# A change to a kernel

A Trainium2 kernel in Tile for eight cores. Each change is traced through the code before it is run; then its result is given, and at the end why.

## The inputs

From the reference program:

~~~python
kernel_name = 'mk_seq_preln_d1_jaxref_r8_2ebc8a'
_drawn_inputs = setup_float32
def setup_float32(seed: int=0):
    np.random.seed(seed)
    _w = jnp.asarray
    def _L0_attn_setup():
        import jax, jax.numpy as jnp
        import numpy as np
        HIDDEN = 256
        N_HEADS = 16
        HEAD_DIM = HIDDEN // N_HEADS
        def rotate_half(x):
            x1, x2 = jnp.split(x, 2, axis=-1)
            return jnp.concatenate([-x2, x1], axis=-1)
        key = jax.random.key(0)
        k0, k1, k2, k3, k4 = jax.random.split(key, 5)
        B, S = (1, 256)
        scale = 1.0 / np.sqrt(HIDDEN)
        return {'hidden_states': jax.random.normal(k0, (B, S, HIDDEN), dtype=jnp.float32), 'Wq': jax.random.normal(k1, (HIDDEN, HIDDEN), dtype=jnp.float32) * scale, 'Wk': jax.random.normal(k2, (HIDDEN, HIDDEN), dtype=jnp.float32) * scale, 'Wv': jax.random.normal(k3, (HIDDEN, HIDDEN), dtype=jnp.float32) * scale, 'Wo': jax.random.normal(k4, (HIDDEN, HIDDEN), dtype=jnp.float32) * scale, 'gate': jnp.zeros((1, N_HEADS, 1, 1), dtype=jnp.float32)}
    _L0_attn_in = _L0_attn_setup()
    def _L0_ffn_setup():
        import jax, jax.numpy as jnp
        import numpy as np
        B, S, D, H = (4, 256, 256, 1024)
        def fwht(x):
            orig_shape = x.shape
            n = orig_shape[-1]
            x = x.reshape(-1, n)
            h = 1
            while h < n:
                xb = x.reshape(-1, n // (2 * h), 2, h)
                a = xb[:, :, 0, :]
                b = xb[:, :, 1, :]
                x = jnp.stack([a + b, a - b], axis=2).reshape(-1, n)
                h *= 2
            scale = jnp.asarray(1.0 / np.sqrt(n), dtype=x.dtype)
            return (x * scale).reshape(orig_shape)
        key = jax.random.key(0)
        kx, k1, k2, k3 = jax.random.split(key, 4)
        x = jax.random.normal(kx, (B, S, D), dtype=jnp.float32)
        W1 = jax.random.normal(k1, (H, D), dtype=jnp.float32) * (1.0 / np.sqrt(D))
        W2 = jax.random.normal(k2, (D, H), dtype=jnp.float32) * (1.0 / np.sqrt(H))
        W3 = jax.random.normal(k3, (H, D), dtype=jnp.float32) * (1.0 / np.sqrt(D))
        return {'x': x, 'W1': W1, 'W2': W2, 'W3': W3}
    _L0_ffn_in = _L0_ffn_setup()
    _d = {'L0_attn_hidden_states': _L0_attn_in['hidden_states'], 'L0_attn_Wq': _L0_attn_in['Wq'], 'L0_attn_Wk': _L0_attn_in['Wk'], 'L0_attn_Wv': _L0_attn_in['Wv'], 'L0_attn_Wo': _L0_attn_in['Wo'], 'L0_attn_gate': _L0_attn_in['gate'], 'L0_ffn_W1': _L0_ffn_in['W1'], 'L0_ffn_W2': _L0_ffn_in['W2'], 'L0_ffn_W3': _L0_ffn_in['W3']}
    _x0 = _d['L0_attn_hidden_states']
    _d['L0_attn_hidden_states'] = jax.random.normal(jax.random.fold_in(jax.random.key(0), 1), (4, 256, 256), dtype=_x0.dtype)
    del _x0
    return _d
def setup_float32(seed=0):
    import zlib
    import numpy as np
    out = dict(_drawn_inputs(seed))
    spreads = {'L0_attn_gate': (0.0, 2.0)}
    factors = {}
    for name, (base, spread) in spreads.items():
        noise = np.random.default_rng([zlib.crc32(name.encode()), seed]).standard_normal(out[name].shape)
        drawn = base * np.exp(spread * noise) if base else spread * noise
        out[name] = jnp.asarray(drawn.astype(out[name].dtype))
    for name, factor in factors.items():
        out[name] = (out[name] * factor).astype(out[name].dtype)
    return out
def setup_inputs():
    return {k: jnp.asarray(v).astype(jnp.bfloat16) for k, v in setup_float32(0).items()}
~~~

## The kernel

This version passes the check below.

~~~python
from contextlib import ExitStack
import numpy as np
import ml_dtypes
import concourse.bass as bass
from concourse import mybir
from concourse.libnrt import CoreAddress, get_dma_mask_from_physical
from concourse.replica_groups import logical_to_physical_core_id
BF = mybir.dt.bfloat16
F32 = mybir.dt.float32
ACT = mybir.ActivationFunctionType
ALU = mybir.AluOpType
AX = mybir.AxisListType
GROUPS = [list(range(8))]
Z_MAX = 1e30
EPS_HI = float(np.float32(256e-5).astype(ml_dtypes.bfloat16))
EPS_LO = 256e-5 - EPS_HI
def _to_rank0(arm):
    rank = arm.logical % 8
    phys = [logical_to_physical_core_id(arm.logical - rank + r, arm.node_id_4) for r in range(8)]
    masks = [get_dma_mask_from_physical(phys[r], phys[0]) for r in range(8)]
    return rank, CoreAddress.from_physical(phys[0]), masks
def input_shard_spec():
    eight = ("core_a", "core_b", "hbm")
    return {
        "L0_attn_hidden_states": (("core_a", "core_b"), None, None),
        "L0_ffn_W1": (eight, None),
        "L0_ffn_W3": (eight, None),
        "L0_ffn_W2": (eight, None),
    }
def _tables():
    had = np.array([[1.0]], dtype=np.float32)
    while had.shape[0] < 128:
        had = np.block([[had, had], [had, -had]])
    inv = 1.0 / 10000.0 ** (np.arange(0, 256, 2, dtype=np.float32) / 256)
    ang = inv[:, None] * np.arange(256, dtype=np.float32)[None, :]
    blk = (np.arange(128)[:, None] // 16 == np.arange(8)[None, :]).astype(np.float32)
    bf = ml_dtypes.bfloat16
    a = np.concatenate([np.eye(128, dtype=np.float32), blk], axis=1).astype(bf)
    cs = np.concatenate([np.cos(ang), np.sin(ang)], axis=1).astype(bf)
    cen = (np.eye(256, dtype=np.float32) - 1.0 / 256).reshape(2, 128, 256).transpose(1, 0, 2).reshape(128, 512)
    h8 = np.kron(had[:8, :8].T, np.eye(32, dtype=np.float32)).reshape(4, 2, 32, 256).transpose(0, 2, 1, 3).reshape(128, 512)
    return a, had.astype(bf), cs, cen.astype(bf), h8.astype(bf)
def kernel(tc, ins, outs):
    nc = tc.nc
    x = ins["L0_attn_hidden_states"]
    out = outs[0]
    t_a, t_h, t_cs, t_cen, t_h8 = _tables()
    d_a = nc.inline_tensor(t_a, name="tab_a")
    d_h = nc.inline_tensor(t_h, name="tab_h")
    d_h8 = nc.inline_tensor(t_h8, name="tab_h8")
    d_cen = nc.inline_tensor(t_cen, name="tab_cen")
    d_cs = nc.inline_tensor(t_cs, name="tab_cs")
    with (
        tc.sbuf_pool(name="sb", bufs=1) as sb,
        tc.sbuf_pool(name="wk", bufs=2) as wk,
        tc.psum_pool(name="ps", bufs=2) as ps,
        tc.psum_pool(name="ps1", bufs=1) as ps1,
        ExitStack() as left,
        ExitStack() as right,
    ):
        pid_pe = nc.tensor.partition_id()
        half_pe = pid_pe % 2
        off_pe = half_pe * 128
        pid_dv = nc.vector.partition_id()
        half_dv = pid_dv % 2
        off_dv = half_dv * 128
        off_po = (nc.gpsimd.partition_id() % 2) * 128
        xb = sb.tile([128, 2, 256], BF, name="xb")
        ta = sb.tile([128, 136], BF, name="ta")
        th = sb.tile([128, 128], BF, name="th")
        tcs = sb.tile([128, 512], BF, name="tcs")
        cen = sb.tile([128, 2, 256], BF, name="cen")
        wq = sb.tile([128, 2, 256], BF, name="wq")
        wk_ = sb.tile([128, 2, 256], BF, name="wk_")
        wv = sb.tile([128, 2, 256], BF, name="wv")
        wo = sb.tile([128, 2, 256], BF, name="wo")
        w1 = sb.tile([128, 256], BF, name="w1")
        w3 = sb.tile([128, 256], BF, name="w3")
        w2 = sb.tile([128, 2, 128], BF, name="w2")
        h8 = sb.tile([128, 2, 256], BF, name="h8")
        gt = sb.tile([128, 16], BF, name="gt")
        def wview(n):
            return ins[n][:, :].rearrange("(c p) i -> p c i", p=128)
        nc.sync.dma_start(out=xb[:], in_=x[0, :, :].rearrange("(c p) d -> p c d", p=128))
        nc.sync.dma_start(out=ta[:], in_=d_a[:, :])
        nc.scalar.dma_start(out=wk_[:], in_=wview("L0_attn_Wk"))
        nc.scalar.preload_act_table_set("natural_log_exp_and_others")
        nc.sync.dma_start(out=wq[:], in_=wview("L0_attn_Wq"))
        nc.sync.dma_start(out=gt[:], in_=ins["L0_attn_gate"][:, :, :, :].rearrange("a h b c -> a (h b c)").broadcast_to([128, 16]))
        nc.sync.dma_start(out=wv[:], in_=wview("L0_attn_Wv"))
        nc.gpsimd.dma_start(out=tcs[:], in_=d_cs[:, :])
        nc.gpsimd.dma_start(out=w1[:], in_=ins["L0_ffn_W1"][:, :])
        nc.gpsimd.dma_start(out=w3[:], in_=ins["L0_ffn_W3"][:, :])
        nc.sync.dma_start(out=w2[:].rearrange("p a b -> p (a b)"), in_=ins["L0_ffn_W2"][:, :].rearrange("d (v q) -> v d q", v=4))
        for c in range(2):
            nc.sync.dma_start(out=wo[:, c, :], in_=ins["L0_attn_Wo"][c * 128:(c + 1) * 128, :])
        nc.sync.dma_start(out=cen[:].rearrange("p a b -> p (a b)"), in_=d_cen[:, :])
        nc.sync.dma_start(out=th[:], in_=d_h[:, :])
        nc.sync.dma_start(out=h8[:].rearrange("p a b -> p (a b)"), in_=d_h8[:, :])
        ident = ta[:, 0:128]
        near = sb.tile([128, 3, 256], BF, name="near")
        far = sb.tile([128, 4, 256], BF, name="far")
        eps = sb.tile([128, 1], F32, name="eps")
        dyn = sb.tile([128, 512], BF, name="dyn")
        wqm = sb.tile([128, 2, 544], BF, name="wqm")
        va = sb.tile([128, 2, 16, 18], BF, name="va")
        junk = sb.tile([128, 512], BF, name="junk")
        one = sb.tile([128, 1], BF, name="one")
        avg = sb.tile([128, 128], BF, name="avg")
        epsm = sb.tile([128, 128], BF, name="epsm")
        xc = sb.tile([128, 2, 256], BF, name="xc")
        full = sb.tile([128, 128], BF, name="full")
        woc = sb.tile([128, 2, 256], BF, name="woc")
        woT = sb.tile([128, 2, 256], BF, name="woT")
        nc.vector.memset(junk[:], 0.0)
        nc.vector.memset(eps[:], 1e-5)
        nc.vector.memset(wqm[:], 0.0)
        nc.vector.memset(one[:], 1.0)
        nc.vector.memset(full[:], 1.0)
        nc.vector.memset(avg[:], 1.0 / 256)
        nc.vector.memset(epsm[:], 0.0)
        nc.vector.memset(epsm[0:1, :], EPS_HI)
        nc.vector.memset(epsm[32:33, :], EPS_LO)
        nc.vector.memset(dyn[0:1, bass.ds(off_dv, 1)], 0.0)
        nc.vector.memset(dyn[0:1, bass.ds(off_dv + 256, 1)], 0.0)
        nc.gpsimd.memset(near[:], 0.0)
        nc.gpsimd.memset(far[:], 0.0)
        def scopy(out, in_):
            return nc.scalar.copy(out=out, in_=in_)
        def vcopy(out, in_):
            return nc.vector.tensor_copy(out=out, in_=in_)
        halves = {}
        def use(stack, key, n, bufs):
            stack.close()
            halves[key] = stack.enter_context(tc.psum_pool(name=f"{key}{n}", bufs=bufs, side="left" if key == "x" else "right", reuse_waits="tile"))
        use(left, "x", 0, 2)
        use(right, "y", 0, 2)
        places = dict(warm="y", wkp="x", wqp0="x", wvp="y", kps0="y", kps1="y", qps0="x", qps1="x", av0="y",
                      wop="y", av10="x", av11="x", cp1="y", wtp="x", var="y", u0="x", u1="y", u2="x", u3="y")
        def bank(shape, dt, name, key=None):
            return halves[key or places[name]].tile(shape, dt, name=name, tag="s")
        def transposes(w, p):
            for ic in range(2):
                for oc in range(2):
                    nc.tensor.transpose(p[:, ic, oc, :], w[:, oc, ic * 128:(ic + 1) * 128], ident)
            return p[:].rearrange("p a b c -> p (a b c)")
        def warm(d, n, rhs):
            for _ in range(n):
                nc.tensor.matmul(d[:, 0:rhs.free_size()], lhsT=junk[:, 0:128], rhs=rhs, start=True, stop=True)
        with tc.manual_schedule(engines={mybir.EngineType.PE, mybir.EngineType.Activation, mybir.EngineType.DVE}):
            d = bank([128, 512], F32, "warm")
            warm(d, 3, junk[:])
            warm(d, 1, junk[:].rearrange("p (a b) -> p a b", a=2)[:, bass.ds(half_pe, 1), :])
            warm(d, 1, junk[:, bass.ds(off_pe, 128)])
            warm(d, 2, junk[:])
            st = sb.tile([128, 2, 6], F32, name="st")
            mv = sb.tile([128, 2, 2], F32, name="mv")
            rs = [sb.tile([128, 1], F32, name=f"rs{i}") for i in range(2)]
            for i in range(2):
                nc.vector.bn_stats(out=st[:, i, :], in_=xb[:, i, :])
            for i in range(2):
                nc.vector.bn_aggr(out=mv[:, i, :], in_=st[:, i, :])
            for i in range(2):
                nc.scalar.activation(out=rs[i][:], in_=mv[:, i, 1:2], func=ACT.Ln, bias=eps[:])
            for i in range(2):
                nc.scalar.activation(out=rs[i][:], in_=rs[i][:], func=ACT.Exp, scale=-0.5)
            for i in range(2):
                nc.vector.tensor_scalar(out=xc[:, i, :], in0=xb[:, i, :], scalar1=mv[:, i, 0:1], scalar2=None, op0=ALU.subtract)
            gc = sb.tile([128, 16], F32, name="gc")
            nc.vector.tensor_scalar(out=gc[:], in0=gt[:], scalar1=60.0, scalar2=-60.0, op0=ALU.min, op1=ALU.max)
            dg = sb.tile([128, 2, 128], BF, name="dg")
            for i in range(2):
                nc.vector.tensor_scalar(out=dg[:, i, :], in0=ident, scalar1=rs[i][:], scalar2=None, op0=ALU.mult)
            wkT = sb.tile([128, 2, 256], BF, name="wkT")
            scopy(wkT[:].rearrange("p a b -> p (a b)"), transposes(wk_, bank([128, 2, 2, 128], BF, "wkp")))
            wqp = [bank([128, 2, 128], BF, "wqp0"), ps1.tile([128, 2, 128], BF, name="wqp1", tag="mm")]
            def flip_wq(ic):
                for oc in range(2):
                    nc.tensor.transpose(wqp[ic][:, oc, :], wq[:, oc, ic * 128:(ic + 1) * 128], ident)
            flip_wq(0)
            xnT = sb.tile([128, 2, 256], BF, name="xnT")
            for i in range(2):
                p = ps.tile([128, 2, 128], BF, name="tpx", tag="tp")
                for c in range(2):
                    nc.tensor.transpose(p[:, c, :], xc[:, i, c * 128:(c + 1) * 128], ident)
                vcopy(xnT[:, :, i * 128:(i + 1) * 128], p[:])
            flip_wq(1)
            rsb = ps1.tile([128, 256], F32, name="rsb", tag="av")
            for i in range(2):
                nc.tensor.matmul(rsb[:, 128 * i:128 * i + 128], lhsT=full[:], rhs=dg[:, i, :], start=True, stop=True)
            def wqm_half(ic, mul):
                mul(out=wqm[:, ic, :].rearrange("p (r x) -> p r x", r=2)[:, :, 0:256].rearrange("p r (h y) -> p r h y", y=32)[:, :, :, 0:16],
                    in_=wqp[ic][:].rearrange("p a (h r e) -> p r (a h) e", r=2, e=16))
            wqm_half(0, lambda out, in_: nc.scalar.mul(out=out, in_=in_, mul=0.25))
            wqm_half(1, lambda out, in_: nc.vector.tensor_scalar(out=out, in0=in_, scalar1=0.25, scalar2=None, op0=ALU.mult))
            tcr = sb.tile([128, 512], BF, name="tcr")
            for i in (1, 0):
                nc.vector.tensor_tensor(out=tcr[:, 256 * i:256 * i + 256], in0=rsb[:], in1=tcs[:, 256 * i:256 * i + 256], op=ALU.mult)
            ge = sb.tile([128, 2, 16], F32, name="ge")
            for i, sg in enumerate((1.0, -1.0)):
                nc.scalar.activation(out=ge[:, i, :], in_=gc[:], func=ACT.Exp, scale=sg)
            for kh in range(2):
                nc.gpsimd.tensor_scalar(out=va[:, kh, :, 16:18], in0=ge[:].rearrange("p i h -> p h i"), scalar1=1.0, scalar2=None, op0=ALU.add)
            wvp = bank([128, 2, 2, 128], BF, "wvp")
            kps = [bank([128, 256], F32, f"kps{c}") for c in range(2)]
            def kproj(i):
                for oc in range(2):
                    for ic in range(2):
                        nc.tensor.matmul(kps[oc][:, i * 128:(i + 1) * 128], lhsT=wkT[:, ic, oc * 128:(oc + 1) * 128], rhs=xnT[:, ic, i * 128:(i + 1) * 128], start=ic == 0, stop=ic == 1)
            kproj(0)
            kproj(1)
            qps = [bank([128, 2, 128], F32, f"qps{c}") for c in range(2)]
            for oc in range(2):
                for par in range(2):
                    for ic in range(2):
                        nc.tensor.matmul(qps[oc][:, par, :], lhsT=wqm[:, ic, par * 256 + oc * 128:par * 256 + (oc + 1) * 128], rhs=xnT[:, ic, bass.ds(off_pe, 128)], start=ic == 0, stop=ic == 1)
            wvf = transposes(wv, wvp)
            wp = ps1.tile([128, 4, 128], BF, name="wp", tag="mm")
            for i, w in enumerate((w1, w3)):
                for dc in range(2):
                    nc.tensor.transpose(wp[:, 2 * i + dc, :], w[:, dc * 128:(dc + 1) * 128], ident)
            wvT = sb.tile([128, 2, 256], BF, name="wvT")
            cos, sin = tcr[:, 0:256], tcr[:, 256:512]
            cosq = tcr[:, bass.ds(off_dv, 128)].unsqueeze(1).broadcast_to([128, 2, 128])
            cosp = tcr[:, bass.ds(off_po, 128)].unsqueeze(1).broadcast_to([128, 2, 128])
            sinq = tcr[:, bass.ds(off_dv + 256, 128)].unsqueeze(1).broadcast_to([128, 2, 128])
            kb0 = sb.tile([128, 256], BF, name="kb0")
            qb = sb.tile([128, 2, 2, 128], BF, name="qb")
            kr = [sb.tile([128, 256], BF, name=f"kr{c}") for c in range(2)]
            qm = [sb.tile([128, 2, 128], BF, name=f"qm{c}") for c in range(2)]
            scopy(kb0[:], kps[0][:])
            for c in range(2):
                scopy(qb[:, c, :, :], qps[c][:])
            scopy(wvT[:].rearrange("p a b -> p (a b)"), wvf)
            def vmul(shape, name, in0, in1, eng=nc.vector):
                t = sb.tile(shape, BF, name=name)
                eng.tensor_tensor(out=t[:], in0=in0, in1=in1, op=ALU.mult)
                return t
            kk, qq = [128, 256], [128, 2, 128]
            k1s = vmul(kk, "k1s", kps[1][:], sin)
            k0s = vmul(kk, "k0s", kb0[:], sin, nc.gpsimd)
            q1c = vmul(qq, "q1c", qb[:, 1, :, :], cosp, nc.gpsimd)
            k0c = vmul(kk, "k0c", kb0[:], cos)
            q0c = vmul(qq, "q0c", qb[:, 0, :, :], cosq)
            q1s = vmul(qq, "q1s", qb[:, 1, :, :], sinq)
            nc.vector.tensor_tensor(out=kr[0][:], in0=k0c[:], in1=k1s[:], op=ALU.subtract)
            nc.vector.tensor_tensor(out=qm[0][:], in0=q0c[:], in1=q1s[:], op=ALU.subtract)
            k1c = vmul(kk, "k1c", kps[1][:], cos)
            q0s = vmul(qq, "q0s", qb[:, 0, :, :], sinq)
            nc.vector.tensor_tensor(out=kr[1][:], in0=k1c[:], in1=k0s[:], op=ALU.add)
            w13 = sb.tile([128, 4, 128], BF, name="w13")
            wall = sb.tile([128, 8, 4, 128], BF, name="wall")
            scopy(w13[:], wp[:])
            with tc.collective(replica_groups=GROUPS, shared_outs=[wall[:]], sems=1) as cc:
                (recv,) = cc.sems
                inc = cc.remote_dma_broadcast_einops(
                    wall[:].rearrange("p r a b -> p r (a b)"), w13[:].rearrange("p a b -> p (a b)"),
                    remote_sem=recv, repeat="R p f -> S p R f")
                cc.wait_inc(recv, inc, acquire=[wall[:]])
            es = []
            def pair(c, g, key):
                s = halves[key].tile([128, 2, 2, 2, 128], F32, name="sp", tag="s")
                for kh in range(2):
                    for i in range(2):
                        h = 32 * (g + i)
                        nc.tensor.matmul(s[:, i, kh, :, :], lhsT=kr[c][h:h + 32, kh * 128:(kh + 1) * 128], rhs=qm[c][h:h + 32, :, :], start=True, stop=True)
                return s
            def exps2(s):
                e = sb.tile([128, 2, 2, 2, 128], BF, name=f"es{len(es)}")
                nc.scalar.activation(out=e[:].rearrange("p a b c d -> p (a b c d)"), in_=s[:].rearrange("p a b c d -> p (a b c d)"), func=ACT.Exp)
                es.extend([e[:, 0], e[:, 1]])
            def exps(s):
                e = sb.tile([128, 2, 2, 128], BF, name=f"es{len(es)}")
                nc.scalar.activation(out=e[:].rearrange("p b c d -> p (b c d)"), in_=s[:].rearrange("p b c d -> p (b c d)"), func=ACT.Exp)
                es.append(e[:])
            nc.vector.tensor_tensor(out=qm[1][:], in0=q1c[:], in1=q0s[:], op=ALU.add)
            ktp = [ps.tile([128, 2, 128], BF, name="ktp0", tag="tp"), ps1.tile([128, 2, 128], BF, name="ktp1", tag="av")]
            ek = [sb.tile([128, 2, 128], BF, name=f"ek{c}") for c in range(2)]
            rk = [sb.tile([128, 2, 128], BF, name=f"rk{c}") for c in range(2)]
            def flip_k(c):
                for kh in range(2):
                    nc.tensor.transpose(ktp[c][:, kh, :], kr[c][:, kh * 128:(kh + 1) * 128], ident)
            def features(c):
                nc.vector.tensor_scalar(out=rk[c][:], in0=ktp[c][:], scalar1=0.0, scalar2=None, op0=ALU.max)
                nc.vector.tensor_scalar(out=ek[c][:], in0=ek[c][:], scalar1=1.0, scalar2=None, op0=ALU.min)
            flip_k(0)
            qs = sb.tile([128, 2, 128], BF, name="qs")
            rq = sb.tile([128, 2, 128], BF, name="rq")
            eq = sb.tile([128, 2, 128], BF, name="eq")
            nc.scalar.activation(out=ek[0][:], in_=ktp[0][:], func=ACT.Exp)
            features(0)
            use(left, "x", 1, 1)
            ss = [pair(0, 0, "x")]
            exps2(ss[0])
            vps = ps1.tile([128, 2, 256], F32, name="vps", tag="mm")
            for kh in range(2):
                for ic in range(2):
                    nc.tensor.matmul(vps[:, kh, :], lhsT=xnT[:, ic, kh * 128:(kh + 1) * 128], rhs=wvT[:, ic, :], start=ic == 0, stop=ic == 1)
            flip_k(1)
            w2p = ps.tile([128, 256], F32, name="w2p", tag="tp")
            for a in range(2):
                nc.tensor.matmul(w2p[:], lhsT=w2[:, a, :], rhs=h8[:, a, :], start=a == 0, stop=a == 1)
            use(right, "y", 1, 1)
            ss.append(pair(0, 2, "y"))
            for c in range(2):
                nc.gpsimd.tensor_tensor(out=qs[:, c, :], in0=qm[c][:, 0, :], in1=qm[c][:, 1, :], op=ALU.add)
            nc.gpsimd.tensor_scalar(out=rq[:], in0=qs[:], scalar1=0.0, scalar2=None, op0=ALU.max)
            nc.scalar.activation(out=ek[1][:], in_=ktp[1][:], func=ACT.Exp)
            for kh in range(2):
                nc.vector.tensor_scalar(out=va[:, kh, :, 0:16], in0=vps[:, kh, :].rearrange("p (h e) -> p h e", e=16), scalar1=rs[kh][:], scalar2=None, op0=ALU.mult)
            features(1)
            w2t = sb.tile([128, 256], BF, name="w2t")
            vcopy(w2t[:], w2p[:])
            nc.scalar.activation(out=eq[:], in_=qs[:], func=ACT.Exp, scale=4.0)
            exps2(ss[1])
            ss = [pair(1, 0, "x")]
            use(right, "y", 2, 2)
            av0 = bank([128, 8, 17], F32, "av0")
            def attend(c, g, p, h0):
                for par in range(2):
                    for kh in range(2):
                        nc.tensor.matmul(p[:, h0 + par, :], lhsT=es[4 * c + g][:, kh, par, :], rhs=va[:, kh, 8 * c + 2 * g + par, 0:17], start=kh == 0, stop=kh == 1)
            s3 = ps.tile([128, 2, 2, 128], F32, name="s3", tag="tp")
            s2 = ps1.tile([128, 2, 2, 128], F32, name="s2", tag="av")
            def last_scores():
                for kh in range(2):
                    for g, t in ((2, s2), (3, s3)):
                        nc.tensor.matmul(t[:, kh, :, :], lhsT=kr[1][32 * g:32 * g + 32, kh * 128:(kh + 1) * 128], rhs=qm[1][32 * g:32 * g + 32, :, :], start=True, stop=True)
            mw = ps.tile([128, 400], F32, name="mw", tag="tp")
            w2h = mw[:, 144:400]
            mps = [ps1.tile([128, 8, 18], F32, name="mps0", tag="mm")[:], mw[:, 0:144].rearrange("p (h e) -> p h e", e=18)]
            for c in range(2):
                if c == 1:
                    last_scores()
                for i, f in enumerate((rk[c], ek[c])):
                    for kh in range(2):
                        nc.tensor.matmul(mps[c], lhsT=f[:, kh, :], rhs=va[:, kh, 8 * c:8 * c + 8, :], start=i + kh == 0, stop=i + kh == 2)
            nc.tensor.matmul(w2h, lhsT=th[:], rhs=w2t[:], start=True, stop=True)
            for g in range(4):
                attend(0, g, av0, 2 * g)
            nc.vector.tensor_scalar(out=eq[:], in0=eq[:], scalar1=1.0, scalar2=0.25, op0=ALU.min, op1=ALU.mult)
            bc = sb.tile([128, 8, 32], BF, name="bc")
            w2all = sb.tile([128, 8, 8, 32], BF, name="w2all")
            def norm(p, col, n, t, r=None):
                if r is None:
                    r = wk.tile([128, n], F32, name="rc")[:]
                nc.vector.reciprocal(out=r, in_=p[:, :, col])
                nc.vector.tensor_tensor(out=t[:], in0=p[:, :, 0:16], in1=r.unsqueeze(2).broadcast_to([128, n, 16]), op=ALU.mult)
            def flip(t, n, name, copy=vcopy, cp=None):
                tf = t[:].rearrange("p h e -> p (h e)")
                if cp is None:
                    cp = ps.tile([128, n, 128], BF, name="cp", tag="tp")
                for i in range(n):
                    nc.tensor.transpose(cp[:, i, :], tf[:, i * 128:(i + 1) * 128], ident)
                cT = sb.tile([128, n, 128], BF, name="cT" + name)
                copy(cT[:], cp[:])
                return cT
            mb = sb.tile([128, 2, 8, 18], BF, name="mb")
            for c in range(2):
                if c == 1:
                    nc.vector.tensor_tensor(out=rq[:], in0=rq[:], in1=eq[:], op=ALU.add)
                nc.vector.tensor_tensor(out=mb[:, c, :, :], in0=mps[c], in1=ta[:, 128:136].unsqueeze(2).broadcast_to([128, 8, 18]), op=ALU.mult)
            exps2(ss[0])
            exps(s3)
            exps(s2)
            es[6], es[7] = es[7], es[6]
            t_0 = sb.tile([128, 8, 16], BF, name="t_0")
            t_1 = sb.tile([128, 8, 16], BF, name="t_1")
            t_m = sb.tile([128, 16, 16], BF, name="t_m")
            rz = sb.tile([128, 16], F32, name="rz")
            rm = sb.tile([128, 16], F32, name="rm")
            y = sb.tile([128, 256], BF, name="y")
            def residual_t(n):
                opT = [ps1.tile([128, 128], F32, name=f"opT{i}{n}", tag=("mm", "av")[i]) for i in range(2)]
                for i in range(2):
                    nc.tensor.matmul(opT[i][:], lhsT=xc[:, bass.ds(half_pe, 1), 128 * i:128 * i + 128], rhs=ident, start=True, stop=False)
                return opT
            def project_t(opT, cT, idx, c, stop=False):
                for i in range(2):
                    nc.tensor.matmul(opT[i][:], lhsT=woc[:, c, 128 * i:128 * i + 128], rhs=cT[:, idx, :], start=False, stop=stop)
            def residual(n):
                yps = [ps.tile([128, 128], F32, name=f"yp{i}{n}", tag="tp") for i in range(2)]
                for i in range(2):
                    nc.tensor.matmul(yps[i][:].unsqueeze(1), lhsT=ident, rhs=xb[:, bass.ds(half_pe, 1), 128 * i:128 * i + 128], start=True, stop=False)
                return yps
            def project(yps, cT, idx, c):
                for i in range(2):
                    nc.tensor.matmul(yps[i][:], lhsT=cT[:, idx, :], rhs=woT[:, c, 128 * i:128 * i + 128], start=False, stop=False)
            def ffn(opT, pieces, main):
                n = "" if main else "_x"
                sq = sb.tile([128, 2, 128], BF, name="sq" + n)
                rst = sb.tile([128, 128], BF, name="rst" + n)
                x1T = sb.tile([128, 2, 128], BF, name="x1T" + n)
                x2T = sb.tile([128, 2, 128], BF, name="x2T" + n)
                for i in range(2):
                    nc.scalar.activation(out=sq[:, i, :], in_=opT[i][:], func=ACT.Square)
                if main:
                    vcopy(woT[:, 1, :], wtp[:, 1, :, :])
                for i in range(2):
                    vcopy(x1T[:, i, :], opT[i][:])
                vz = bank([128, 144], F32, "var")
                var, zp = vz[:, 0:128], vz[0:1, 128:144]
                nc.tensor.matmul(var, lhsT=avg[:], rhs=epsm[:], start=True, stop=False)
                yps = residual(n)
                for p in pieces[0:2]:
                    project(yps, *p)
                for i in range(2):
                    nc.tensor.matmul(var, lhsT=avg[:], rhs=sq[:, i, :], start=False, stop=i == 1)
                for p in pieces[2:4]:
                    project(yps, *p)
                nc.scalar.activation(out=rst[:], in_=var, func=ACT.Abs_reciprocal_sqrt)
                if main:
                    nc.tensor.matmul(zp, lhsT=one[:], rhs=okh[:], start=True, stop=True)
                if main:
                    tc.keep_in_program_order(nc.scalar.preload_act_table_set("silu_and_others"))
                for i in range(2):
                    nc.vector.tensor_tensor(out=x2T[:, i, :], in0=x1T[:, i, :], in1=rst[:], op=ALU.mult)
                if main:
                    nc.vector.tensor_reduce(out=zc[:], in_=zp, axis=AX.X, op=ALU.min)
                    nc.vector.tensor_scalar(out=flag[:], in0=zc[:], scalar1=127.5, scalar2=None, op0=ALU.is_lt)
                hid = sb.tile([128, 8, 128], BF, name="hid" + n)
                gs = sb.tile([128, 8, 128], BF, name="gs" + n)
                runs = ((0, 1), (1, 2), (3, 2), (5, 1), (6, 1), (7, 1))
                us = [bank([128, 2, nr, 128], F32, f"u{k}") if r0 < 6 else ps1.tile([128, 2, nr, 128], F32, name="ut", tag=("mm", "av")[r0 - 6]) for k, (r0, nr) in enumerate(runs)]
                def up(k, r, i, dc):
                    nc.tensor.matmul(us[k][:, i, r, :], lhsT=wall[:, runs[k][0] + r, 2 * i + dc, :], rhs=x2T[:, dc, :], start=dc == 0, stop=dc == 1)
                for k in range(3):
                    up(k, 0, 1, 0)
                for k, (r0, nr) in enumerate(runs):
                    for r in range(nr):
                        for i in (1, 0):
                            for dc in range(2):
                                if k > 2 or r + dc > 0 or i == 0:
                                    up(k, r, i, dc)
                    u = us[k]
                    sl = slice(r0, r0 + nr)
                    nc.scalar.activation(out=gs[:, sl, :], in_=u[:, 0, :, :], func=ACT.Silu)
                    nc.vector.tensor_tensor(out=hid[:, sl, :], in0=u[:, 1, :, :], in1=gs[:, sl, :], op=ALU.mult)
                for c in range(8):
                    for i in range(2):
                        nc.tensor.matmul(yps[i][:], lhsT=hid[:, c, :], rhs=w2all[:, 4 * i:4 * i + 4, c, :], start=False, stop=c == 7)
                bad = nc.values_load(flag[0:1, 0:1], min_val=0, max_val=1) if main else None
                vcopy(y[:, 0:128], yps[0][:])
                scopy(y[:, 128:256], yps[1][:])
                return bad
            nc.vector.tensor_scalar(out=bc[:].rearrange("p a b -> p (a b)"), in0=w2h, scalar1=1.0 / 32.0, scalar2=None, op0=ALU.mult)
            nc.vector.reciprocal(out=rz[:, 0:8], in_=av0[:, :, 16])
            with tc.collective(replica_groups=GROUPS, shared_outs=[w2all[:]], sems=1) as cc:
                (recv,) = cc.sems
                inc = cc.remote_dma_broadcast_einops(
                    w2all[:].rearrange("p r a b -> p r (a b)"), bc[:].rearrange("p a b -> p (a b)"),
                    remote_sem=recv, repeat="R p f -> S p R f")
                cc.wait_inc(recv, inc, acquire=[w2all[:]])
            nc.vector.tensor_tensor(out=t_0[:], in0=av0[:, :, 0:16], in1=rz[:, 0:8].unsqueeze(2).broadcast_to([128, 8, 16]), op=ALU.mult)
            use(left, "x", 2, 2)
            wop = bank([128, 2, 256], F32, "wop")
            def flip_cen(ic):
                for oc in range(2):
                    nc.tensor.matmul(wop[:, ic, :], lhsT=wo[:, oc, ic * 128:(ic + 1) * 128], rhs=cen[:, oc, :], start=oc == 0, stop=oc == 1)
            flip_cen(0)
            mo = ps1.tile([128, 16, 18], F32, name="mo", tag="mm")
            for c in range(2):
                nc.tensor.matmul(mo[:, 8 * c:8 * c + 8, :], lhsT=rq[:, c, :], rhs=mb[:, c, :, :], start=True, stop=True)
            av1 = [bank([128, 4, 17], F32, f"av1{i}") for i in range(2)]
            for g in range(2):
                attend(1, g, av1[0], 2 * g)
            flip_cen(1)
            def times(t, p, r):
                n = r.free_size()
                nc.vector.tensor_tensor(out=t, in0=p[:, :, 0:16], in1=r.unsqueeze(2).broadcast_to([128, n, 16]), op=ALU.mult)
            nc.vector.reciprocal(out=rm[:], in_=mo[:, :, 17])
            times(t_m[:], mo, rm[:])
            nc.vector.reciprocal(out=rz[:, 8:12], in_=av1[0][:, :, 16])
            cT0 = flip(t_0, 1, "0")
            times(t_1[:, 0:4, :], av1[0], rz[:, 8:12])
            attend(1, 3, av1[1], 2)
            scopy(woc[:], wop[:])
            tc.keep_in_program_order(nc.scalar.preload_act_table_set("abs_reciprocal_sqrt_and_small"))
            attend(1, 2, av1[1], 0)
            nc.vector.reciprocal(out=rz[:, 12:16], in_=av1[1][:, :, 16])
            times(t_1[:, 4:8, :], av1[1], rz[:, 12:16])
            cTm = flip(t_m, 2, "m")
            opT = residual_t("")
            cp1 = bank([128, 1, 128], BF, "cp1")
            wtp = bank([128, 2, 2, 128], BF, "wtp")
            def flip_wo(ic):
                for oc in range(2):
                    nc.tensor.transpose(wtp[:, ic, oc, :], wo[:, oc, ic * 128:(ic + 1) * 128], ident)
            flip_wo(0)
            flip_wo(1)
            project_t(opT, cT0, 0, 0)
            cT1 = flip(t_1, 1, "1", cp=cp1)
            for c in range(2):
                project_t(opT, cTm, c, c)
            project_t(opT, cT1, 0, 1, stop=True)
            vcopy(woT[:, 0, :], wtp[:, 0, :, :])
            okl = sb.tile([128, 16], BF, name="okl")
            okh = sb.tile([128, 16], BF, name="okh")
            nc.vector.tensor_scalar(out=okl[:], in0=rz[:], scalar1=1.0 / Z_MAX, scalar2=None, op0=ALU.is_gt)
            nc.vector.scalar_tensor_tensor(out=okh[:], in0=rz[:], scalar=1e25, in1=okl[:], op0=ALU.is_lt, op1=ALU.mult)
            zc = sb.tile([1, 1], F32, name="zc")
            flag = sb.tile([1, 1], mybir.dt.int32, name="flag")
            bad = ffn(opT, ((cT0, 0, 0), (cTm, 0, 0), (cTm, 1, 1), (cT1, 0, 1)), True)
        with tc.If(bad == 1, preferred_fallthrough_block=False):
            avx = ps1.tile([128, 16, 17], F32, name="avx", tag="av")
            for c in range(2):
                for g in range(4):
                    sx = bank([128, 2, 256], F32, "sx", "xy"[g % 2])
                    for par in range(2):
                        nc.tensor.matmul(sx[:, par, :], lhsT=qm[c][32 * g:32 * g + 32, par, :], rhs=kr[c][32 * g:32 * g + 32, :], start=True, stop=True)
                    nm = wk.tile([128, 2], F32, name="nm")
                    nc.vector.tensor_reduce(out=nm[:], in_=sx[:], axis=AX.X, op=ALU.max, negate=True)
                    px = wk.tile([128, 2, 256], BF, name="px")
                    for par in range(2):
                        nc.scalar.activation(out=px[:, par, :], in_=sx[:, par, :], func=ACT.Exp, bias=nm[:, par:par + 1])
                    pt = ps.tile([128, 2, 2, 128], BF, name="pt", tag="tp")
                    for par in range(2):
                        for kh in range(2):
                            nc.tensor.transpose(pt[:, par, kh, :], px[:, par, kh * 128:(kh + 1) * 128], ident)
                    pT = wk.tile([128, 2, 2, 128], BF, name="pT")
                    vcopy(pT[:], pt[:])
                    for par in range(2):
                        h = 8 * c + 2 * g + par
                        for kh in range(2):
                            nc.tensor.matmul(avx[:, h, :], lhsT=pT[:, par, kh, :], rhs=va[:, kh, h, 0:17], start=kh == 0, stop=kh == 1)
            t_x = sb.tile([128, 16, 16], BF, name="t_x")
            norm(avx, 16, 16, t_x)
            cTx = flip(t_x, 2, "x")
            opx = residual_t("_x")
            parts = ((cTm, 0, 0), (cTm, 1, 1), (cTx, 0, 0), (cTx, 1, 1))
            for i, p in enumerate(parts):
                project_t(opx, *p, stop=i == 3)
            ffn(opx, parts, False)
        with tc.collective(replica_groups=GROUPS, shared_outs=[near[:], far[:]], sems=2) as cc:
            recv_n, recv_f = cc.sems
            for arm in tc.SwitchCoreId([mybir.EngineType.Pool], n=512):
                rank, dst, masks = _to_rank0(arm)
                if rank == 0:
                    cc.wait_entry_barrier(synchronizes=[near[:], far[:]])
                    cc.wait_inc(recv_n, sum(bin(m).count("1") for m in masks[1:4]), acquire=[near[:]])
                    cc.wait_inc(recv_f, sum(bin(m).count("1") for m in masks[4:8]), acquire=[far[:]])
                elif rank < 4:
                    cc.remote_dma(near[:, rank - 1, :], y[:], remote_sem=recv_n,
                                  pid=dst.pnc, routing_id=dst.rid, dma_engine_mask=masks[rank])
                else:
                    cc.remote_dma(far[:, rank - 4, :], y[:], remote_sem=recv_f,
                                  pid=dst.pnc, routing_id=dst.rid, dma_engine_mask=masks[rank])
        rows = out[:, :, :].flatten_outer_dims()
        for c in range(2):
            nc.scalar.dma_start(out=rows[c * 64:c * 64 + 64, :], in_=y[c * 64:c * 64 + 64, :])
        nc.sync.dma_start(out=rows[128:512, :].rearrange("(r p) f -> p r f", p=128), in_=near[:])
        nc.sync.dma_start(out=rows[512:1024, :].rearrange("(r p) f -> p r f", p=128), in_=far[:])
~~~

## The check

Each version is built for the chip and then run in the instruction-level simulator with its race detector on. The run must end, and the outputs must be finite and agree with the reference within bounds. A version can fail by a data race, a semaphore race, a deadlock, NaN or inf, wrong values, a read of memory that it has not written, or a refusal by the build. The simulator fills memory that was never written with NaN and refuses most reads of bytes that still belong to an earlier tile. Tile gives a tile its slot at its first write; tiles of one tag take their slots in the order in which the code first writes them, while other ready work may be reordered; a deadlock over slots is found when the kernel is built.

## Change 1, to the kernel above

~~~diff
--- before.py
+++ after.py
@@ -326,16 +326,12 @@
                 for kh in range(2):
                     for g, t in ((2, s2), (3, s3)):
                         nc.tensor.matmul(t[:, kh, :, :], lhsT=kr[1][32 * g:32 * g + 32, kh * 128:(kh + 1) * 128], rhs=qm[1][32 * g:32 * g + 32, :, :], start=True, stop=True)
-            mw = ps.tile([128, 400], F32, name="mw", tag="tp")
-            w2h = mw[:, 144:400]
-            mps = [ps1.tile([128, 8, 18], F32, name="mps0", tag="mm")[:], mw[:, 0:144].rearrange("p (h e) -> p h e", e=18)]
-            for c in range(2):
-                if c == 1:
-                    last_scores()
+            mps = [ps1.tile([128, 8, 18], F32, name="mps0", tag="mm")[:], ps.tile([128, 8, 18], F32, name="mps1", tag="tp")[:]]
+            for c in range(2):
                 for i, f in enumerate((rk[c], ek[c])):
                     for kh in range(2):
                         nc.tensor.matmul(mps[c], lhsT=f[:, kh, :], rhs=va[:, kh, 8 * c:8 * c + 8, :], start=i + kh == 0, stop=i + kh == 2)
-            nc.tensor.matmul(w2h, lhsT=th[:], rhs=w2t[:], start=True, stop=True)
+            last_scores()
             for g in range(4):
                 attend(0, g, av0, 2 * g)
             nc.vector.tensor_scalar(out=eq[:], in0=eq[:], scalar1=1.0, scalar2=0.25, op0=ALU.min, op1=ALU.mult)
@@ -443,14 +439,6 @@
                 vcopy(y[:, 0:128], yps[0][:])
                 scopy(y[:, 128:256], yps[1][:])
                 return bad
-            nc.vector.tensor_scalar(out=bc[:].rearrange("p a b -> p (a b)"), in0=w2h, scalar1=1.0 / 32.0, scalar2=None, op0=ALU.mult)
-            nc.vector.reciprocal(out=rz[:, 0:8], in_=av0[:, :, 16])
-            with tc.collective(replica_groups=GROUPS, shared_outs=[w2all[:]], sems=1) as cc:
-                (recv,) = cc.sems
-                inc = cc.remote_dma_broadcast_einops(
-                    w2all[:].rearrange("p r a b -> p r (a b)"), bc[:].rearrange("p a b -> p (a b)"),
-                    remote_sem=recv, repeat="R p f -> S p R f")
-                cc.wait_inc(recv, inc, acquire=[w2all[:]])
             nc.vector.tensor_tensor(out=t_0[:], in0=av0[:, :, 0:16], in1=rz[:, 0:8].unsqueeze(2).broadcast_to([128, 8, 16]), op=ALU.mult)
             use(left, "x", 2, 2)
             wop = bank([128, 2, 256], F32, "wop")
@@ -461,10 +449,13 @@
             mo = ps1.tile([128, 16, 18], F32, name="mo", tag="mm")
             for c in range(2):
                 nc.tensor.matmul(mo[:, 8 * c:8 * c + 8, :], lhsT=rq[:, c, :], rhs=mb[:, c, :, :], start=True, stop=True)
-            av1 = [bank([128, 4, 17], F32, f"av1{i}") for i in range(2)]
+            aw = bank([128, 324], F32, "av11")
+            w2h = aw[:, 68:324]
+            av1 = [bank([128, 4, 17], F32, "av10")[:], aw[:, 0:68].rearrange("p (h e) -> p h e", e=17)]
             for g in range(2):
                 attend(1, g, av1[0], 2 * g)
             flip_cen(1)
+            nc.tensor.matmul(w2h, lhsT=th[:], rhs=w2t[:], start=True, stop=True)
             def times(t, p, r):
                 n = r.free_size()
                 nc.vector.tensor_tensor(out=t, in0=p[:, :, 0:16], in1=r.unsqueeze(2).broadcast_to([128, n, 16]), op=ALU.mult)
@@ -494,6 +485,14 @@
                 project_t(opT, cTm, c, c)
             project_t(opT, cT1, 0, 1, stop=True)
             vcopy(woT[:, 0, :], wtp[:, 0, :, :])
+            nc.vector.tensor_scalar(out=bc[:].rearrange("p a b -> p (a b)"), in0=w2h, scalar1=1.0 / 32.0, scalar2=None, op0=ALU.mult)
+            nc.vector.reciprocal(out=rz[:, 0:8], in_=av0[:, :, 16])
+            with tc.collective(replica_groups=GROUPS, shared_outs=[w2all[:]], sems=1) as cc:
+                (recv,) = cc.sems
+                inc = cc.remote_dma_broadcast_einops(
+                    w2all[:].rearrange("p r a b -> p r (a b)"), bc[:].rearrange("p a b -> p (a b)"),
+                    remote_sem=recv, repeat="R p f -> S p R f")
+                cc.wait_inc(recv, inc, acquire=[w2all[:]])
             okl = sb.tile([128, 16], BF, name="okl")
             okh = sb.tile([128, 16], BF, name="okh")
             nc.vector.tensor_scalar(out=okl[:], in0=rz[:], scalar1=1.0 / Z_MAX, scalar2=None, op0=ALU.is_gt)
~~~

### Trace

1. The diff, in order.
 - Hunk 1: `mw` is gone. `mps[1]` becomes its own `ps` tile (tag `tp`). `last_scores()` moves behind both `mps` groups, and the `w2h` matmul is removed here.
 - Hunk 2: four things are removed from before `t_0`: the `bc` scaling, `nc.vector.reciprocal(out=rz[:, 0:8], in_=av0[:, :, 16])`, the `w2all` collective and its `wait_inc`.
 - Hunk 3: `aw` [128, 324] F32 in the "x" pool holds `av1[1]` (columns 0-67) and `w2h` (68-323). The `w2h` matmul follows `flip_cen(1)`.
 - Hunk 4: the block removed by hunk 2 returns after `vcopy(woT[:, 0, :], ...)`.

2. Hunk 1, tag `tp`, two slots. The first writes now run `ktp0`, `w2p`, `mps1`, `s3`, then `cp` of `flip(t_0...)`. Can `mps1` start? `ktp0` is last read by `features(0)`, earlier on VectorE. `s3` needs `w2p` drained by `vcopy(w2t[:], w2p[:])`, also earlier and not dependent on `s3`. `cp` needs `mps1` read by the `mb` multiply, which precedes `t_0`. Each waits only on earlier work.

3. `s2` uses tag `av` after `ktp1`, which `features(1)` drains. `exps(s3)` and `exps(s2)` still follow `last_scores()`. The accumulation of `mps[1]` is flagged at i+kh = 0 and closed at 2, and nothing else shares its bank now. Closed.

4. Hunk 3 size: 324 x 4 = 1296 bytes, inside one 2048-byte bank. `places` has `av11` and `av10`, both "x", so both names resolve. Does a start flag in the shared bank damage a sum? The Trainium skill says such a matmul clears written-bits, not data, over the whole bank on its quadrants. The `w2h` matmul is one start-and-stop instruction; the `attend` pairs (kh = 0, then 1) come later and each closes before the next opens. No group is open across another's start. `w2t` was written long before. Values survive until `bc` reads them.

5. "x" slots: `av10` is first written by `attend(1, 0, ...)`, `aw` by the `w2h` matmul, then `wtp` needs a free slot. `av10` is drained by `times(t_1[:, 0:4, :], ...)`, before `wtp`. `u0` comes in `ffn`, after `bc` has read `aw`. Closed.

6. Hunk 2, the reader left behind: `nc.vector.tensor_tensor(out=t_0[:], in0=av0[:, :, 0:16], in1=rz[:, 0:8].unsqueeze(2)...)`. Who writes `rz[:, 0:8]` before it? `rz` is `sb.tile([128, 16], F32, name="rz")`, a single tile with no memset. Its writers are: `rz[:, 8:12]` (after `t_0`), `rz[:, 12:16]` (later still), and `rz[:, 0:8]`, now in hunk 4, after `cT1` and `project_t`. `norm` only writes its own `rc` when `r` is None, and is called once, inside the `If`.

7. Could VectorE run the moved reciprocal first? `manual_schedule` names DVE among its engines, so the printed order stands, and dependency tracking makes the later write wait for the earlier read. So on head 0 through head 7, `t_0` multiplies by eight columns that nothing has written. Every core executes this; no branch guards it. At that point `rz` has had no first write, so it has no slot contents of its own at all.

8. Does the late reciprocal also block a slot? `av0`, `wop`, `cp1` share the two "y" slots. `av0` is now held until hunk 4, while `vcopy` of `cT1` from `cp1` precedes that on VectorE. If `cp1` had to take `av0`'s slot, a cycle would form. But `scopy(woc[:], wop[:])` frees `wop` first, and slots come from a free pool, so `cp1` can take that one; `var` follows in `ffn` after the drains. A strict rotation would deadlock, which the printed code does not settle.

9. The moved collective: `bc` is written before the broadcast, and `w2all` is first read at the end of `ffn` behind `wait_inc`. One increment source, one wait. Closed.

10. Weighing: the read of `rz[:, 0:8]` ahead of its only writer is certain on every schedule. The slot cycle is only possible, and NaN in `t_0` would be a consequence of the read. The forecast is a refused read of never-written memory, with a build deadlock as the lesser alternative.

Verdict before the run: it reads memory that it has not written, or goes out of bounds (chance of passing: 2 in 100).

### Result

The version read memory that it had not written, or went out of bounds.

~~~text
concourse.bass_interp.WorkerFailure: Worker process crashed during simulation: 1 (exit code 1), 2 (exit code 1), 4 (exit code 1), 6 (exit code 1)
Worker 1 raised RuntimeError: Attempt to read data for sbuf tensor rz_423 (id: 80) accessed memory that's uninitialized
(The other workers' errors are in this exception's `raised`, and on stderr.)
~~~

## Trying a fix

Step 6 found this fault. The uninitialized SBUF tensor `rz_423`, id 80, is `rz`, whose columns 0 to 7 `t_0` reads before their only write. Worker 1's error is printed; workers 2, 4 and 6 are only listed. The reciprocal must precede `t_0`; the moved collective can stay.

~~~diff
--- before.py
+++ after.py
@@ -440,4 +440,5 @@
                 scopy(y[:, 128:256], yps[1][:])
                 return bad
+            nc.vector.reciprocal(out=rz[:, 0:8], in_=av0[:, :, 16])
             nc.vector.tensor_tensor(out=t_0[:], in0=av0[:, :, 0:16], in1=rz[:, 0:8].unsqueeze(2).broadcast_to([128, 8, 16]), op=ALU.mult)
             use(left, "x", 2, 2)
@@ -487,5 +488,4 @@
             vcopy(woT[:, 0, :], wtp[:, 0, :, :])
             nc.vector.tensor_scalar(out=bc[:].rearrange("p a b -> p (a b)"), in0=w2h, scalar1=1.0 / 32.0, scalar2=None, op0=ALU.mult)
-            nc.vector.reciprocal(out=rz[:, 0:8], in_=av0[:, :, 16])
             with tc.collective(replica_groups=GROUPS, shared_outs=[w2all[:]], sems=1) as cc:
                 (recv,) = cc.sems
~~~

VectorE now fills `rz[:, 0:8]` from the finished `av0` before `t_0` reads it, and `av0` is free after `t_0`. No tile is added, and `aw` still takes 1296 of 2048 bytes. The later `bc` broadcast was hidden by the crash, but its only reader follows `wait_inc`. The remaining risk is a second fault around `aw` or that collective, which the order of groups makes unlikely. Chance of passing: 92 in 100.

The patched version passed the check.

The run confirms the cause and the forecast: with the reciprocal ahead of `t_0` the check passes, and no second fault shows around `aw` or the late broadcast; a chip run was not made. The patch cures the fault. It gives up only the reciprocal's late place; the `bc` scaling and the `w2all` collective stay late. Any place between `rz = sb.tile(...)` and `t_0` that is outside the function bodies defined there would serve as well.

## Why change 1 failed

The rule that decides the case comes from the check: the simulator refuses a VectorE read of bytes that were never written. Before the change the reciprocal stood directly in front of the collective, ahead of `t_0`.

A chip would be harmed too (not run): the Trainium skill's PSUM page calls the VectorE queue strict FIFO, so the multiply would use whatever SBUF held there, and `t_0` feeds the main pass through `cT0`.

The trace in hindsight. Step 6 decided it, and step 7 fixed the order through `manual_schedule`.

Step 9 is false in "One increment source": `GROUPS` holds eight cores, and each sender of a `repeat=` push adds 2 to every receiver's semaphore (16 in all, 32 for a Shared destination). The one `wait_inc` is no instruction by default; it is the later reads of `w2all` that wait, through `acquire=`. The finding does not depend on it.

Step 8 left a slot cycle open on how `cp1` gets its slot. The failure arose in simulation, so the build found no deadlock. The patched version reads `av0` last at `t_0` again, so that longer hold is gone.

To carry over. When a block is moved later as a unit, list every tile slice it writes, not only the ones its collective needs, and look for readers that stayed behind. Here one reciprocal in the block served `t_0`, which did not move.
